# A change to a kernel

A Trainium2 kernel in raw Bass. Each change is traced through the code before it is run; then its result is given, and at the end why.

## The inputs

From the reference program:

~~~python
kernel_name = 'mk_xattn_ffn_d2_seqx_r4_f1dec4'
~~~

The reference program's inputs, by name, type and shape:

~~~text
x: float32 [4, 512, 512]
ctx_1024: float32 [4, 512, 256]
L0_xattn_Wq: float32 [128, 256]
L0_xattn_bq: float32 [128]
L0_xattn_Wk: float32 [128, 256]
L0_xattn_bk: float32 [128]
L0_ffn_gate_cp: float32 [8134]
L0_ffn_up_cp: float32 [8134]
L0_ffn_down_cp: float32 [8134]
L1_xattn_in_proj_w: float32 [512, 256]
L1_xattn_conv_w: float32 [512, 1, 4]
L1_xattn_conv_b: float32 [512]
L1_xattn_x_proj_w: float32 [48, 512]
L1_xattn_dt_proj_w: float32 [512, 16]
L1_xattn_dt_proj_b: float32 [512]
L1_xattn_A_log: float32 [512, 16]
L1_xattn_D: float32 [512]
L1_ffn_gate_kernel: float32 [512, 32]
L1_ffn_gate_proj: float32 [32, 512, 192]
L1_ffn_up_proj: float32 [32, 512, 192]
L1_ffn_down_proj: float32 [32, 192, 512]
~~~

## The kernel

This version passes the check below. Parts that the changes do not touch are left out, as marked.

~~~python
from contextlib import ExitStack
import numpy as np
import concourse.bass as bass
from concourse import mybir
ds = bass.ds
F32 = mybir.dt.float32
F32R = mybir.dt.float32r
F16 = mybir.dt.float16
U8, I32, U32 = mybir.dt.uint8, mybir.dt.int32, mybir.dt.uint32
ALU = mybir.AluOpType
ACT = mybir.ActivationFunctionType
AX = mybir.AxisListType.X
P = 128
NB, L, D = 4, 512, 512
DC = 256
KC = D // P
LT = L // P
NT = NB * LT
# ... lines 19 to 21 left out
NE, M, TOPK = 32, 192, 8
EPS = 1e-5
# ... lines 24 to 31 left out
UNROLL = 8
HALF = UNROLL // 2
AHEAD = UNROLL - 2
NTILE = -(-(NB * L * TOPK // P + NE - 1) // UNROLL) * UNROLL
NMETA = NTILE + UNROLL
NSTEP = NMETA + 2
PADS = 4
NSLOT, NRAW = 4, 2
SPLIT_AHEAD, LOAD_AHEAD = 2, 3
LOADED = 4 * 16
NKEPT = 3 * LT
FIELDS = 8
CODE, EXPERT, SLOT, DRAIN, LOADS, SPLITS, GO, RLOADS = range(FIELDS)
CODE_BITS = 5
# ... lines 46 to 51 stand in the diff
    n = INTER * D
    t = np.linspace(0.0, NCTRL - 1.0, n, dtype=np.float64)
    i = np.clip(np.floor(t).astype(np.int64), 0, NCTRL - 2)
    t0, ia = t[::P], i[::P]
    ib = np.minimum(ia + 1, NCTRL - 2)
    r = (NCTRL - 1.0) / (n - 1)
    cubic = 0.5 * np.array([[0, -1, 2, -1], [2, 0, -5, 3], [0, 1, 4, -3], [0, 0, -1, 1]], np.float64)
    table = np.zeros((KC, 2, 4, 4, INTER))
    taps = np.zeros((KC, 2, 4, INTER), np.int64)
# ... lines 61 to 86 left out
def build(nc, a):
# ... lines 88 to 94 left out
    with ctx:
        X = ctx.enter_context(nc.sbuf_tensor("X", [P, NT, D], F32))
        ident = ctx.enter_context(nc.sbuf_tensor("ident", [P, P], F32))
        negA = ctx.enter_context(nc.sbuf_tensor("negA", [P, KC, NS], F32))
        kept = ctx.enter_context(nc.sbuf_tensor("kept", [P, 2, NKEPT], F32))
        bank = [ctx.enter_context(nc.psum_tensor(f"bank{i}", [P, 512], F32)) for i in range(8)]
# ... lines 101 to 109 left out
        meta = ctx.enter_context(nc.sbuf_tensor("meta", [1, FIELDS, NMETA], I32))
        idx_all = ctx.enter_context(nc.sbuf_tensor("idx_all", [P, NMETA], I32))
        W = Weights(nc, ctx, a)
        block_c(nc, a, X, ident, kept, bank, meta, idx_all, W, y0_d, y1_d, rows_d, joined)
        block_d(nc, a, X, ident, bank, meta, idx_all, W, rows_d, passed)
def mem(nc, s, block_name):
    def sb(name, shape, dt=F32):
        return s.enter_context(nc.sbuf_tensor(f"{block_name}_{name}", shape, dt))
    def sem(name):
        return s.enter_context(nc.semaphore(f"{block_name}_{name}"))
    return sb, sem
def block_a(nc, a, X, ident, negA, kept, bank, powers, first_coef, words, coef_d, dt_d, dtu_d, y0_d, bc_d, passed):
    with ExitStack() as s:
        sb, sem = mem(nc, s, "A")
# ... lines 124 to 139 left out
        pos, ex, one, ln = (sb(n, [P, KC, L]) for n in ("pos", "ex", "one", "ln"))
# ... lines 141 to 145 left out
        ld_r, r_done, c_ps, c_hi, c_lo, coef_out = (sem(n) for n in ("ld_r", "r_done", "c_ps", "c_hi", "c_lo", "coef_out"))
        ld_in, ld_first, ld_x, ld_qk, ld_w, ld_ctx = (sem(n) for n in ("ld_in", "ld_first", "ld_x", "ld_qk", "ld_w", "ld_ctx"))
        qk_ps, qk_sb = sem("qk_ps"), sem("qk_sb")
        in_ps, conv_seed, conv_step, conv_done, u_done = (sem(n) for n in ("in_ps", "conv_seed", "conv_step", "conv_done", "u_done"))
        ln_step, ln_root, xn_done, xT_ps, xT_sb = (sem(n) for n in ("ln_step", "ln_root", "xn_done", "xT_ps", "xT_sb"))
        e_ps, row_max, att_exp, att_inv, att_done = (sem(n) for n in ("e_ps", "row_max", "att_exp", "att_inv", "att_done"))
        aT_ps, aT_act, aT_dve, o_ps, x1_done = (sem(n) for n in ("aT_ps", "aT_act", "aT_dve", "o_ps", "x1_done"))
        xd_ps, xd_hi, xd_lo, xd_sb, dt_ps, dt_abs, dt_pos = (sem(n) for n in ("xd_ps", "xd_hi", "xd_lo", "xd_sb", "dt_ps", "dt_abs", "dt_pos"))
# ... lines 154 to 499 left out
def ln_tile(v, X, t, mv, rstd, out):
    mean, scale = (c.rearrange("p o -> p o") for c in (mv[:, ds(t, 1), 0], rstd[:, ds(t, 1)]))
    return v.tensor_scalar(out, X[:, ds(t, 1), :].rearrange("p o n -> p (o n)"), mean, scale, ALU.subtract, ALU.mult)
def block_b(nc, a, X, ident, negA, kept, bank, hT_hi, hT_lo, coef, words, powers, coef_d, dt_d, dtu_d, bc_d, y0_d, y1_d, passed, joined):
    with ExitStack() as s:
        sb, sem = mem(nc, s, "B")
# ... lines 506 to 510 left out
        NI, NBC, NR, NDU = 3, 3, 4, KC + 1
# ... lines 512 to 515 left out
        spare = dtu[:, NDU - 1, :]
# ... lines 517 to 529 left out
        stats, root, xn_done, tr, hT_first, hT_done = (sem(n) for n in ("stats", "root", "xn_done", "tr", "hT_first", "hT_done"))
# ... lines 531 to 534 left out
        STEPS = NB * NS
# ... lines 536 to 582 left out
        def _(sp):
# ... lines 584 to 605 left out
            steps = {drive_op(s): (s, True) for s in range(STEPS)}
# ... lines 607 to 828 left out
        def _(v):
# ... lines 830 to 961 left out
            late_sums(EARLY[2 * LT:]).then_inc(stats, 1)
            v.wait_ge(stats, 6)
            for t in EARLY:
                i = v.bn_aggr(late_mv[:, t, :], late_st[:, t, :])
            i.then_inc(stats, 1)
            v.wait_ge(stats, 7)
            v.tensor_scalar(kept[:, 0, :], late_mv[:, :, 1], EPS, None, ALU.add).then_inc(stats, 1)
# ... lines 969 to 972 left out
            v.reciprocal(kept[:, 0, :], kept[:, 0, :]).then_inc(stats, 1)
            v.wait_ge(stats, 9)
            v.scalar_tensor_tensor(out=kept[:, 1, :], in0=late_mv[:, :, 0], scalar=-1.0, in1=kept[:, 0, :], op0=ALU.mult, op1=ALU.mult).then_inc(stats, 1)
# ... lines 976 to 1020 left out
def block_c(nc, a, X, ident, kept, bank, meta, idx_all, W, y0_d, y1_d, rows_d, joined):
    with ExitStack() as s:
        sb, sem = mem(nc, s, "C")
        st, mv, rstd, shift = sb("st", [P, LT, 6]), sb("mv", [P, LT, 2]), sb("rstd", [P, LT]), sb("shift", [P, LT])
        st2, mv2, rstd2, shift2 = sb("st2", [P, NT, 6]), sb("mv2", [P, NT, 2]), sb("rstd2", [P, NT]), sb("shift2", [P, NT])
        spare = [t[:, 2:4, :].rearrange("p s n -> p (s n)").bitcast(F32) for t in (W.gu_hi, W.gu_lo)]
        small = [t[:, 2:4, :].rearrange("p s n -> p (s n)").bitcast(F32) for t in (W.d_hi, W.d_lo)]
# ... lines 1028 to 1065 stand in the diff
        ends_done, endsT_ps, past_done, meta_ps, meta_sb, m_step, hot_done, hot_used, stored = (
            sem(n) for n in ("ends_done", "endsT_ps", "past_done", "meta_ps", "meta_sb", "m_step", "hot_done", "hot_used", "stored"))
# ... lines 1068 to 1074 stand in the diff
            def load_y(b):
                sp.dma_start(y[b % 2], y0_d[b]).then_inc(ld_y[b % 2], 16)
            def store_rows(b):
                sp.wait_ge(row_done, 4 * b + 4)
                sp.dma_start(rows_d[b * L:(b + 1) * L, 0:D].rearrange("(t p) n -> p t n", p=P), row[b % 2][:, :, :]).then_inc(row_out[b % 2], 16)
            def store_share(b):
                sp.wait_ge(share_done, b + 1)
                sp.wait_ge(ids_done, 1)
                sp.dma_start(rows_d[b * L:(b + 1) * L, D:ROW].rearrange("(t p) n -> p t n", p=P), share[:, LT * b:LT * b + LT, :]).then_inc(stored, 16)
            def store_x(b):
# ... lines 1085 to 1097 stand in the diff
            store_x(1)
            store_rows(0)
            sp.wait_ge(W.ld, LOADED)
            W.load(sp, 1, 1)
            sp.wait_ge(ld_c, 16 * len(consts))
# ... lines 1103 to 1110 stand in the diff
            sp.dma_start(rows_d[NB * L:NB * L + PADS * P, D:ROW].rearrange("(t p) n -> p t n", p=P), share[:, NT:NT + PADS, :]).then_inc(stored, 16)
            for b in range(NB):
                store_share(b)
            sp.wait_ge(stored, 16 * (3 + 2 * NB))
            for i in range(2):
                sp.wait_ge(row_out[i], 16 * (NB // 2))
            for e in range(SPLIT_AHEAD, LOAD_AHEAD):
                sp.wait_ge(W.gu_split, e - NRAW + 1)
                sp.wait_ge(W.d_split, e - NRAW + 1)
                W.load(sp, e, e % NRAW)
            sp.wait_ge(W.ld, LOADED * LOAD_AHEAD)
# ... lines 1122 to 1172 stand in the diff
            for t in range(LT):
                i = v.bn_stats(st[:, t, :], X[:, NT - LT + t, :])
            i.then_inc(stats, 1)
            v.wait_ge(stats, 1)
            for t in range(LT):
                i = v.bn_aggr(mv[:, t, :], st[:, t, :])
            i.then_inc(stats, 1)
            v.wait_ge(stats, 2)
            v.tensor_scalar(rstd[:, :], mv[:, :, 1], EPS, None, ALU.add).then_inc(stats, 1)
            v.wait_ge(stats, 3)
            nr, nl = [0], [0]
            def ln_next(i):
                nl[0] += 1
                i.then_inc(ln_step, 1)
                v.wait_ge(ln_step, nl[0])
            def step(i):
                nr[0] += 1
                i.then_inc(r_step, 1)
                v.wait_ge(r_step, nr[0])
# ... lines 1192 to 1195 left out
            def one(t):
                return t[:, :].rearrange("p (t o) -> p t o", o=1).broadcast_to([P, LT, NE])
            def add(b):
                for t in range(LT):
                    v.wait_ge(yT_ps, 4 * b + t + 1)
                    v.tensor_tensor(X[:, LT * b + t, :], bank[t][:, :], X[:, LT * b + t, :], ALU.add).then_inc(x2_done, 1)
            def variance(b):
                for t in range(LT):
                    v.wait_ge(x2_done, 4 * b + t + 1)
                    i = v.bn_stats(st2[:, LT * b + t, :], X[:, LT * b + t, :])
# ... lines 1206 to 1251 stand in the diff
            gate(1)
            add(0)
            variance(0)
            add(1)
            gate(2)
# ... lines 1257 to 1274 stand in the diff
            ranked = bank[7][:, :].rearrange("p (t e) -> p t e", t=NT)
            step(v.tensor_scalar(need_i[:, :], total, P - 1.0, None, ALU.add))
            step(v.tensor_scalar(need_s[:, :], need_i[:, :], 7, None, ALU.logical_shift_right))
            step(v.tensor_scalar(need[:, :], need_s[:, :], 1.0, None, ALU.max))
            v.tensor_tensor_scan(ends[:, :], ones_f[:, :], need[:, :], 0.0, ALU.mult, ALU.add).then_inc(ends_done, 1)
            v.wait_ge(ends_done, 1)
# ... lines 1281 to 1309 stand in the diff
            ln_next(v.tensor_scalar(i0, sc, UNROLL - 1.0, None, ALU.add))
            ln_next(v.tensor_scalar(i1, i0, 3, 4, ALU.logical_shift_right, ALU.logical_shift_left))
            ln_next(v.tensor_scalar(meta[:, RLOADS, 1:NMETA], i1[:, 1:NMETA], 16.0, None, ALU.add))
# ... lines 1313 to 1328 stand in the diff
                    q = LT * b + t
                    at, by = (kept[:, 1, q:q + 1], kept[:, 0, q:q + 1]) if b < NB - 1 else (shift[:, t:t + 1], guess[:, t:t + 1])
                    act.activation(z[b][:, t, :], X[:, q, :], ACT.Silu, bias=at, scale=by).then_inc(z_done, 1)
# ... lines 1332 to 1387 stand in the diff
            act.wait_ge(slots_done, 1)
            for t in range(NT):
                if t >= 2:
# ... lines 1391 to 1435 stand in the diff
                    pe.matmul(bank[7][:, t * NE:(t + 1) * NE], before[:, :], chosen[:, t, :], start=t == 0, stop=t == NT - 1)
                    if t < NT - 1:
                        later = chosen[:, t:t + 1, :].broadcast_to([P, NT - 1 - t, NE])
                        pe.matmul(bank[7][:, (t + 1) * NE:NT * NE], ones[:, :], later, start=False, stop=False)
                    mm = pe.matmul(bank[3][:, 0:NE], ones[:, :], chosen[:, t, :], start=t == 0, stop=t == NT - 1)
                mm.then_inc(rank_ps, 1)
# ... lines 1442 to 1473 stand in the diff
            for t in range(NT):
# ... lines 1475 to 1482 stand in the diff
        sb, sem = mem(nc, ctx, "W")
        self.a = a
        self.raw_gu, self.raw_d = sb("raw_gu", [P, NRAW, KC * GUW]), sb("raw_d", [P, NRAW, 2 * D])
        self.gu_hi, self.gu_lo = (sb(f"gu_{h}", [P, NSLOT, KC * GUW], F32R) for h in ("hi", "lo"))
        self.d_hi, self.d_lo = (sb(f"d_{h}", [P, NSLOT, 2 * D], F32R) for h in ("hi", "lo"))
        self.ld, self.gu_hi_done, self.d_hi_done, self.gu_split, self.d_split, self.cleared = (sem(n) for n in ("ld", "gu_hi_done", "d_hi_done", "gu_split", "d_split", "cleared"))
    def clear(self, v, first):
        return v.memset(self.d_hi[0:P - MR, first:first + 2, D:2 * D].bitcast(F32), 0.0)
# ... lines 1491 to 1495 left out
    def slot(t, i):
        return t[:, ds(i, 1), :].rearrange("p o n -> p (o n)")
    def piece(self, sp, e, i, n):
        raw, name, half = (self.raw_gu, "wgu", KC * GUW // 2) if n < 2 else (self.raw_d, "wd", D)
        cols = slice(n % 2 * half, n % 2 * half + half)
        sp.dma_start(self.slot(raw, i)[:, cols], self.a[name][ds(e, 1), :, cols].rearrange("o p n -> p (o n)")).then_inc(self.ld, 16)
# ... lines 1502 to 1504 left out
def block_d(nc, a, X, ident, bank, meta, idx_all, W, rows_d, passed):
    with ExitStack() as s:
        sb, sem = mem(nc, s, "D")
# ... lines 1508 to 1516 left out
        tokens_done, spans_ps, d_step, drains_done = (sem(n) for n in ("tokens_done", "spans_ps", "d_step", "drains_done"))
        pT, piT, pgu, py = bank[0], [bank[1], bank[7]], [bank[2], bank[3]], [bank[4], bank[5]]
        ld_rows = [sem(f"ld_rows{i}") for i in range(UNROLL)]
        added = [sem(f"added{i}") for i in range(4)]
        indexed = sem("indexed")
        xT_ps, xT_first, xT_sb, gu_ps, sil_done, inner_done, iT_ps, iT_first, iT_sb, y_ps, y_sb = (
            sem(n) for n in ("xT_ps", "xT_first", "xT_sb", "gu_ps", "sil_done", "inner_done", "iT_ps", "iT_first", "iT_sb", "y_ps", "y_sb"))
        block = s.enter_context(nc.Block())
        slot = W.slot
# ... lines 1526 to 1536 left out
        def _(sp):
# ... lines 1538 to 1540 left out
            with sp.Fori(0, NTILE // UNROLL) as q:
                with sp.If(field(sp, GO, q * UNROLL, 1) > 0):
                    fetch(sp, loads, LOADS, q * UNROLL)
                    to_load = [held(sp, r, 1) for r in loads]
                    for i in range(UNROLL):
                        t = q * UNROLL + i
                        with sp.If(to_load[i] > 0):
                            e = field(sp, EXPERT, t, NE - 1 - LOAD_AHEAD)
                            sp.wait_ge(W.gu_split, e + (LOAD_AHEAD - NRAW + 1))
                            sp.sem_inc(passed)
                            sp.wait_ge(W.d_split, e + (LOAD_AHEAD - NRAW + 1))
                            sp.sem_inc(passed)
                            raw = ring(sp, e, LOAD_AHEAD, NRAW)
                            for n in range(4):
                                sp.wait_ge(W.ld, (e + LOAD_AHEAD) * LOADED + 16 * n)
# ... lines 1556 to 1563 left out
        def _(pe):
            def turn_rows(i):
                for k in range(KC):
                    mm = pe.transpose(pT[:, k * P:(k + 1) * P], rows[i][:, k * P:(k + 1) * P], ident[:, :])
                mm.then_inc(xT_ps, 1)
# ... lines 1569 to 1610 left out
            with pe.Fori(0, NTILE // UNROLL) as q:
                with pe.If(held(pe, go, 1) > 0):
# ... lines 1613 to 1617 left out
                    for i in range(UNROLL):
# ... lines 1619 to 1630 left out
                        first, last = slice(0, P), slice(P, 2 * P)
# ... lines 1632 to 1640 left out
        def _(act):
# ... lines 1642 to 1647 left out
            def split_gate_up(e1):
                act.wait_ge(W.ld, (e1 + SPLIT_AHEAD) * LOADED)
                act.sem_inc(passed)
                raw, buf = ring(act, e1, SPLIT_AHEAD - 1, NRAW), ring(act, e1, SPLIT_AHEAD - 1, NSLOT)
                act.activation(slot(W.gu_hi, buf), slot(W.raw_gu, raw), ACT.Copy).then_inc(W.gu_hi_done, 1)
            def split_down(e1):
                raw, buf = ring(act, e1, SPLIT_AHEAD - 1, NRAW), ring(act, e1, SPLIT_AHEAD - 1, NSLOT)
                W.split_down_hi(act, raw, buf).then_inc(W.d_hi_done, 1)
# ... lines 1656 to 1683 left out
        def _(v):
            def weigh(tile, i, row, col):
# ... lines 1686 to 1688 left out
                def twice(t):
# ... lines 1690 to 1709 left out
            def step(i):
                nd[0] += 1
                i.then_inc(d_step, 1)
                v.wait_ge(d_step, nd[0])
# ... lines 1714 to 1734 left out
            with v.Fori(0, NTILE // HALF) as q:
                with v.If((held(v, codes[0], CODE_GU * SECOND * SECOND - 1) & CODE_GO) > 0):
                    code = [held(v, r, CODE_GU * SECOND * SECOND - 1) for r in codes]
                    for i in range(HALF):
                        t = q * HALF + i
                        with v.If(code[i] > CODE_GU * SECOND - 1):
                            e1 = v.snap((code[i] >> (GU_BITS + SECOND_BITS)) & (SECOND - 1), min_val=1, max_val=NE - SPLIT_AHEAD)
                            raw, buf = ring(v, e1, SPLIT_AHEAD - 1, NRAW), ring(v, e1, SPLIT_AHEAD - 1, NSLOT)
                            v.wait_ge(W.d_hi_done, e1 + SPLIT_AHEAD)
                            v.sem_inc(passed)
                            v.tensor_tensor(slot(W.d_lo, buf), slot(W.raw_d, raw), slot(W.d_hi, buf), ALU.subtract).then_inc(W.d_split, 1)
                        with v.If((code[i] & (CODE_GU * (SECOND - 1))) > 0):
                            e1 = v.snap((code[i] >> GU_BITS) & (SECOND - 1), min_val=1, max_val=NE - SPLIT_AHEAD)
                            raw, buf = ring(v, e1, SPLIT_AHEAD - 1, NRAW), ring(v, e1, SPLIT_AHEAD - 1, NSLOT)
                            v.wait_ge(W.gu_hi_done, e1 + SPLIT_AHEAD)
                            v.sem_inc(passed)
                            v.tensor_tensor(slot(W.gu_lo, buf), slot(W.raw_gu, raw), slot(W.gu_hi, buf), ALU.subtract).then_inc(W.gu_split, 1)
# ... lines 1752 to 1757 left out
        def _(g):
# ... lines 1759 to 1774 left out
            fetch(g, drains, DRAIN, 0)
            with g.Fori(0, NTILE // UNROLL) as q:
                with g.If(held(g, go, 1) > 0):
                    to_drain = [held(g, r, 1) for r in drains]
                    for i in range(UNROLL):
# ... lines 1780 to 1782 left out
                        if i == HALF:
                            fetch(g, drains, DRAIN, q * UNROLL + UNROLL)
# ... lines 1785 to 1799 left out
def kernel(**inputs):
# ... lines 1801 to 1817 left out
    tiles = np.arange(NMETA, dtype=np.float32)
    arrays = {
# ... lines 1820 to 1830 left out
        "taps_gate": windows(x["L0_ffn_gate_cp"]), "taps_up": windows(x["L0_ffn_up_cp"]),
        "taps_down": windows(x["L0_ffn_down_cp"]).reshape(-1, D, 4).transpose(0, 2, 1).reshape(-1, INTER),
        "gk": chunked(x["L1_ffn_gate_kernel"]),
        "wgu": gu, "wd": down,
        "tok": np.arange(1, NB * L + 1, dtype=np.float32).reshape(NT, P).T[:, None, :] * np.array([1, 2], np.float32)[:, None],
# ... lines 1836 to 1842 stand in the diff
    }
    nc = bacc.Bacc("TRN2", target_bir_lowering=False, num_devices=1)
    a, sent = {}, {}
    for name, v in arrays.items():
        sent[f"in_{name}"] = np.ascontiguousarray(v)
        a[name] = nc.dram_tensor(f"in_{name}", v.shape, mybir.dt.from_np(v.dtype), kind="ExternalInput").ap()
    a["out"] = nc.dram_tensor("out_x", (NB * L + PADS * P, D), F32, kind="ExternalOutput").ap()
    build(nc, a)
    return run(nc, [sent], core_ids=[0]).results[0]["out_x"][:NB * L].reshape(NB, L, D)
~~~

## The check

Each version is built for the chip and then run in the instruction-level simulator with its race detector on. The run must end, and the outputs must be finite and agree with the reference within bounds. A version can fail by a data race, a semaphore race, a deadlock, NaN or inf, wrong values, a read of memory that it has not written, or a refusal by the build. The simulator fills memory that was never written with NaN and refuses most reads of bytes that still belong to an earlier tile.

## Change 1, to the kernel above

~~~diff
--- before.py
+++ after.py
@@ -46,6 +46,7 @@
 CODE_SHARE = 1 << CODE_BITS
 SECOND_BITS = CODE_BITS + 1
 SECOND = 1 << SECOND_BITS
+TAKEN = 1 << 15
 RSQRT_SEED = float(0x5F3759DF)
 CODE_GO, CODE_GU, GU_BITS = CODE_SHARE, 2 * CODE_SHARE, CODE_BITS + 1
 def spline_constants():
@@ -1028,38 +1029,46 @@
         z = [sb(f"z{i}", [P, LT, L])[:, :, :] for i in range(2)] + [small[n].rearrange("p (t l) -> p t l", t=LT) for n in (1, 0)]
         y = [t[:, 0:LT * L].rearrange("p (t l) -> p t l", t=LT) for t in spare]
         HOT_END = LT * L + TOPK * NSTEP // 2
-        hot_t = [t[:, LT * L:HOT_END].bitcast(F16).rearrange("p (k n) -> p k n", k=TOPK) for t in spare]
+        HOT_V = TOPK // 2
+        hot_t = [t[:, LT * L:HOT_END].bitcast(F16) for t in spare]
+        hot_tv = [t[:, 0:HOT_V * NSTEP].rearrange("p (n k) -> p n k", k=HOT_V) for t in hot_t]
+        hot_ta = [t[:, HOT_V * NSTEP:TOPK * NSTEP].rearrange("p (k n) -> p k n", n=NSTEP) for t in hot_t]
         tau, past = (spare[0][0:NE, HOT_END + n * NMETA:HOT_END + (n + 1) * NMETA] for n in range(2))
         tau0 = spare[1][0:1, HOT_END:HOT_END + NMETA]
-        ev, sc, dd, f0, f1, i0, i1 = (small[0][0:1, n * NMETA:(n + 1) * NMETA] for n in range(7))
-        i0, i1 = i0.bitcast(I32), i1.bitcast(I32)
+        ev, sc, dd, n0, n1, i0, i1 = (small[0][0:1, n * NMETA:(n + 1) * NMETA] for n in range(7))
+        n0, n1, i0, i1 = (t.bitcast(I32) for t in (n0, n1, i0, i1))
         row = [sb(f"row{i}", [P, LT, D]) for i in range(2)]
         share = sb("share", [P, NT + PADS, NE + 1])
         gk, hT = sb("gk", [P, KC, NE]), sb("hT", [P, LT, D])
+        per_row, eps = sb("per_row", [P, P]), sb("eps", [P, 1])
         before, ones, ones_f = sb("before", [P, P], F16), sb("ones", [P, P], F16), sb("ones_f", [P, NE])
         pad, tok, padm, tok_id = sb("pad", [P, D]), sb("tok", [P, 2, NT]), sb("padm", [P, NMETA]), sb("tok_id", [P, NT + PADS], I32)
         neg_tf, twice = sb("neg_tf", [P, NT * TOPK]), sb("twice", [P, NMETA])
         guess, part = sb("guess", [P, LT]), sb("part", [P, LT])
         iota_s, iota_t = sb("iota_s", [P, P], F16), sb("iota_t", [P, NSTEP], F16)
-        lg, ex, pr, rest = (sb(n, [P, LT, NE]) for n in ("logit", "expo", "prob", "rest"))
-        mx, sm, inv, tsum, tinv = (sb(n, [P, LT]) for n in ("mx", "sm", "inv", "tsum", "tinv"))
+        lg, ex = ([sb(f"{n}{b}", [P, LT, NE]) for b in range(NB)] for n in ("logit", "expo"))
+        rest = sb("rest", [P, LT, NE])
+        mx, tsum, tinv = (sb(n, [P, LT]) for n in ("mx", "tsum", "tinv"))
         top, top_place = sb("top", [P, LT, TOPK]), sb("top_place", [P, NT, TOPK])
         chosen, place = sb("chosen", [P, NT, NE], F16), sb("place", [P, NT, NE])
         need_i, need_s = sb("need_i", [P, NE], I32), sb("need_s", [P, NE], I32)
         need, ends, base = sb("need", [P, NE]), sb("ends", [P, NE]), sb("base", [P, NE])
         slot_i, slot_s, slot_t = (sb(n, [P, NT * TOPK], I32) for n in ("slot_i", "slot_s", "slot_t"))
-        sf, tf = sb("sf", [P, NT * TOPK]), sb("tf", [P, NT * TOPK])
-        hot_s = [sb(f"hot_s{i}", [P, TOPK, P], F16) for i in range(2)]
-        HOT_V = 2
+        sf, tf = (sb(n, [P, NT, TOPK], F16) for n in ("sf", "tf"))
+        hot_s = [sb(f"hot_s{i}", [P, P, TOPK], F16) for i in range(2)]
+        free = [z[i].rearrange("p t l -> p (t l)").bitcast(F16) for i in range(2)]
+        wide_s = free[0][:, 0:P * TOPK].rearrange("p (n k) -> p n k", k=TOPK)
+        wide_t = free[0][:, P * TOPK:P * TOPK + NSTEP * HOT_V].rearrange("p (n k) -> p n k", k=HOT_V)
+        same = [free[1][:, i * P * TOPK:(i + 1) * P * TOPK].rearrange("p (n k) -> p n k", k=TOPK) for i in range(2)]
         padded = sb("padded", [P, NMETA])
+        steps = sb("steps", [P, NMETA + 1])
         ends_c, need_c = sb("ends_c", [NE, 1]), sb("need_c", [NE, 1])
-        lgT = sb("lgT", [NE, L])
-        ids_done, lgT_done = sem("ids_done"), sem("lgT_done")
+        ids_done, ld_gk, mean_ps, gk_done = (sem(n) for n in ("ids_done", "ld_gk", "mean_ps", "gk_done"))
         slots_done, hot_a_done = sem("slots_done"), sem("hot_a_done")
         ld_y, ld_c = [sem(f"ld_y{i}") for i in range(2)], sem("ld_c")
-        stats, z_done, g0_done, g_done, yT_ps, x2_done = (sem(n) for n in ("stats", "z_done", "g0_done", "g_done", "yT_ps", "x2_done"))
-        ln_step, ln_var, ln_rooted, ln_done, row_done, h_ps, h_sb, lgT_ps, lg_ps = (
-            sem(n) for n in ("ln_step", "ln_var", "ln_rooted", "ln_done", "row_done", "h_ps", "h_sb", "lgT_ps", "lg_ps"))
+        stats, z_done, g_done, yT_ps, x2_done = (sem(n) for n in ("stats", "z_done", "g_done", "yT_ps", "x2_done"))
+        ln_step, ln_var, ln_rooted, ln_done, row_done, h_ps, h_sb, lg_ps = (
+            sem(n) for n in ("ln_step", "ln_var", "ln_rooted", "ln_done", "row_done", "h_ps", "h_sb", "lg_ps"))
         r_step, r_in, r_exp, chosen_done, share_done, rank_ps = (
             sem(n) for n in ("r_step", "r_in", "r_exp", "chosen_done", "share_done", "rank_ps"))
         row_out = [sem(f"row_out{i}") for i in range(2)]
@@ -1068,7 +1077,7 @@
         block = s.enter_context(nc.Block())
         out = a["out"]
         blank = pad[:, :].rearrange("p (o n) -> p o n", o=1).broadcast_to([P, PADS, D])
-        consts = ((gk[:, :, :], "gk"), (before[:, :], "before"), (ones[:, :], "ones"), (ones_f[:, :], "ones_f"), (pad[:, :], "pad"), (tok[:, :, :], "tok"),
+        consts = ((before[:, :], "before"), (ones[:, :], "ones"), (ones_f[:, :], "ones_f"), (pad[:, :], "pad"), (tok[:, :, :], "tok"),
                   (padm[:, :], "padm"), (tok_id[:, :], "tok_id"), (iota_s[:, :], "iota_s"), (iota_t[:, :], "iota_t"), (tau, "tau"), (tau0, "tau0"))
         @block.sync
         def _(sp):
@@ -1085,13 +1094,14 @@
                 sp.wait_ge(x2_done, 4 * b + 4)
                 sp.dma_start(out[b * L:(b + 1) * L, :].rearrange("(t p) n -> p t n", p=P), X[:, b * LT:(b + 1) * LT, :]).then_inc(stored, 16)
             load_y(0)
+            sp.dma_start(gk[:, :, :], a["gk"]).then_inc(ld_gk, 16)
             load_y(1)
             W.load(sp, 0, 0)
             for dst, name in consts:
                 sp.dma_start(dst, a[name]).then_inc(ld_c, 16)
-            sp.wait_ge(g0_done, 1)
+            sp.wait_ge(g_done, 1)
             load_y(2)
-            sp.wait_ge(g_done, 1)
+            sp.wait_ge(g_done, 2)
             sp.wait_ge(joined, 16 * NB)
             load_y(3)
             store_x(0)
@@ -1103,8 +1113,8 @@
             sp.dma_start(out[NB * L:NB * L + PADS * P, :].rearrange("(t p) n -> p t n", p=P), blank).then_inc(stored, 16)
             store_rows(1)
             store_x(2)
+            store_x(3)
             store_rows(2)
-            store_x(3)
             store_rows(3)
             sp.dma_start(rows_d[NB * L:NB * L + PADS * P, 0:D].rearrange("(t p) n -> p t n", p=P), blank).then_inc(stored, 16)
             sp.wait_ge(ids_done, 1)
@@ -1122,51 +1132,56 @@
         @block.gpsimd
         def _(g):
             W.clear(g, 0).then_inc(W.cleared, 1)
+            g.memset(per_row[:, :], 1.0 / D)
+            g.memset(eps[:, :], EPS)
+            g.memset(meta[:, DRAIN, :], 0)
+            g.memset(meta[:, SPLITS, NMETA - 1:NMETA], 0)
             g.memset(share[:, NT:NT + PADS, :], 0.0).then_inc(m_step, 1)
             g.wait_ge(m_step, 1)
             g.wait_ge(ld_y[0], 16)
             g.dma_start(y0_d[NB - 1], y1_d[NB - 1], accum_op=ALU.add, max_dma_last_dim=4 * KC * L).then_inc(joined, 16)
+            def each(t, n, k):
+                return t.rearrange("p (n o) -> p n o", o=1).broadcast_to([P, n, k])
+            g.wait_ge(W.gu_hi_done, 1)
+            g.tensor_tensor(W.slot(W.gu_lo, 0), W.slot(W.raw_gu, 0), W.slot(W.gu_hi, 0), ALU.subtract).then_inc(W.gu_split, 1)
             g.wait_ge(ld_c, 16 * len(consts))
             g.tensor_copy(share[:, :, NE:NE + 1].bitcast(I32), tok_id[:, :].rearrange("p (t o) -> p t o", o=1)).then_inc(ids_done, 1)
-            g.wait_ge(W.gu_hi_done, 1)
-            g.wait_ge(x2_done, LT + 1)
-            g.tensor_tensor(W.slot(W.gu_lo, 0), W.slot(W.raw_gu, 0), W.slot(W.gu_hi, 0), ALU.subtract).then_inc(W.gu_split, 1)
             g.wait_ge(W.d_hi_done, 1)
-            g.wait_ge(x2_done, 2 * LT + 1)
+            g.wait_ge(g_done, 3)
             g.tensor_tensor(W.slot(W.d_lo, 0), W.slot(W.raw_d, 0), W.slot(W.d_hi, 0), ALU.subtract).then_inc(W.d_split, 1)
+            g.wait_ge(yT_ps, 2 * LT)
+            g.tensor_copy(wide_s[:, :, :], each(iota_s[:, :], P, TOPK))
+            g.tensor_copy(wide_t[:, :, :], each(iota_t[:, :], NSTEP, HOT_V)).then_inc(ids_done, 1)
             n = [1]
             def step(i):
                 n[0] += 1
                 i.then_inc(m_step, 1)
                 g.wait_ge(m_step, n[0])
+            g.wait_ge(past_done, 1)
+            g.tensor_scalar(past, tau, ends_c[:, 0:1], None, ALU.is_ge).then_inc(past_done, 1)
             g.wait_ge(meta_sb, 2)
             step(g.tensor_tensor(dd, tau0, sc, ALU.subtract))
             step(g.tensor_scalar(meta[:, EXPERT, :], ev, float(NE - 1), None, ALU.min))
             step(g.tensor_scalar(meta[:, GO, :], ev, float(NE), None, ALU.is_lt))
-            step(g.tensor_scalar(f0, dd, 0.0, None, ALU.is_equal))
-            step(g.tensor_scalar(meta[:, DRAIN, :], ev, 0.0, None, ALU.mult))
-            step(g.tensor_scalar(f1, ev, float(NE - 1 - LOAD_AHEAD), None, ALU.is_le))
-            step(g.tensor_tensor(f1, f1, f0, ALU.mult))
-            step(g.tensor_scalar(meta[:, LOADS, :], f1, 0.0, None, ALU.add))
-            step(g.tensor_scalar(f1, ev, float(NE - 1 - SPLIT_AHEAD), None, ALU.is_le))
-            step(g.tensor_tensor(f1, f1, f0, ALU.mult))
-            step(g.tensor_scalar(dd, ev, 1.0, None, ALU.add))
-            step(g.tensor_tensor(dd, dd, f1, ALU.mult))
-            step(g.tensor_scalar(f1, dd, float(SECOND), None, ALU.mult))
-            step(g.tensor_scalar(f0, dd, 1.0, None, ALU.mult))
-            step(g.tensor_tensor(f0[:, 1:NMETA], f1[:, 0:NMETA - 1], f0[:, 1:NMETA], ALU.add))
-            step(g.tensor_scalar(meta[:, SPLITS, 0:NMETA - 1], f0[:, 1:NMETA], 0.0, None, ALU.add))
-            step(g.tensor_scalar(meta[:, SPLITS, NMETA - 1:NMETA], f0[:, NMETA - 1:NMETA], 0.0, None, ALU.add))
-            step(g.tensor_scalar(f0, ev, float(NE - 1), None, ALU.min))
-            step(g.tensor_scalar(f1, dd, float(CODE_GU), None, ALU.mult))
-            step(g.tensor_tensor(f0[:, 1:NMETA], f1[:, 0:NMETA - 1], f0[:, 1:NMETA], ALU.add))
-            step(g.tensor_scalar(f1, f1, float(SECOND), None, ALU.mult))
-            step(g.tensor_tensor(f0[:, 3:NMETA], f1[:, 0:NMETA - 3], f0[:, 3:NMETA], ALU.add))
-            rounds = f0[:, 1:NTILE + 1].rearrange("p (r t) -> p r t", t=UNROLL)
-            step(g.tensor_scalar(f1, ev, float(NE), float(CODE_GO), ALU.is_lt, ALU.mult))
-            first = f1[:, 0:NTILE].rearrange("p (r t) -> p r t", t=UNROLL)[:, :, 0:1]
+            step(g.tensor_scalar(n0, dd, 0.0, None, ALU.is_equal))
+            step(g.tensor_scalar(n1, ev, float(NE - 1 - LOAD_AHEAD), None, ALU.is_le))
+            step(g.tensor_tensor(meta[:, LOADS, :], n1, n0, ALU.mult))
+            step(g.tensor_scalar(n1, ev, float(NE - 1 - SPLIT_AHEAD), None, ALU.is_le))
+            step(g.tensor_tensor(n1, n1, n0, ALU.mult))
+            step(g.tensor_scalar(n0, ev, 1.0, None, ALU.add))
+            step(g.tensor_tensor(n0, n0, n1, ALU.mult))
+            step(g.tensor_scalar(n1, n0, SECOND, None, ALU.mult))
+            step(g.tensor_tensor(meta[:, SPLITS, 0:NMETA - 1], n1[:, 0:NMETA - 1], n0[:, 1:NMETA], ALU.add))
+            code = meta[:, CODE, :]
+            step(g.tensor_scalar(code, ev, float(NE - 1), None, ALU.min))
+            step(g.tensor_scalar(n1, n0, CODE_GU, None, ALU.mult))
+            step(g.tensor_tensor(code[:, 1:NMETA], n1[:, 0:NMETA - 1], code[:, 1:NMETA], ALU.add))
+            step(g.tensor_scalar(n1, n1, SECOND, None, ALU.mult))
+            step(g.tensor_tensor(code[:, 3:NMETA], n1[:, 0:NMETA - 3], code[:, 3:NMETA], ALU.add))
+            rounds = code[:, 1:NTILE + 1].rearrange("p (r t) -> p r t", t=UNROLL)
+            step(g.tensor_scalar(n1, ev, float(NE), float(CODE_GO), ALU.is_lt, ALU.mult))
+            first = n1[:, 0:NTILE].rearrange("p (r t) -> p r t", t=UNROLL)[:, :, 0:1]
             step(g.tensor_tensor(rounds, rounds, first.broadcast_to([1, NTILE // UNROLL, UNROLL]), ALU.add))
-            step(g.tensor_scalar(meta[:, CODE, :], f0, 0.0, None, ALU.add))
             g.wait_ge(joined, 16 * NB)
         @block.vector
         def _(v):
@@ -1206,46 +1221,45 @@
                 ln_next(i)
                 for t in range(LT):
                     i = v.bn_aggr(mv2[:, LT * b + t, :], st2[:, LT * b + t, :])
-                ln_next(i)
-                q = slice(LT * b, LT * b + LT)
-                v.tensor_scalar(rstd2[:, q], mv2[:, q, 1], EPS, None, ALU.add).then_inc(ln_var, 1)
+                i.then_inc(ln_var, 1)
             def normal(b):
                 q = slice(LT * b, LT * b + LT)
                 v.wait_ge(ln_rooted, b + 1)
                 ln_next(v.reciprocal(rstd2[:, q], rstd2[:, q]))
                 v.scalar_tensor_tensor(out=shift2[:, q], in0=mv2[:, q, 0], scalar=-1.0, in1=rstd2[:, q], op0=ALU.mult, op1=ALU.mult).then_inc(ln_done, 1)
             def route(b):
-                v.wait_ge(lg_ps, b + 1)
-                logits = bank[6][:, b % 2 * P:b % 2 * P + P].rearrange("p (t e) -> p t e", t=LT)
+                v.wait_ge(lg_ps, LT * b + LT)
+                logits = bank[6 + b % 2][:, 0:P].rearrange("p (t e) -> p t e", t=LT)
                 step(v.tensor_reduce(mx[:, :], logits, AX, ALU.max))
-                v.tensor_tensor(lg[:, :, :], logits, one(mx), ALU.subtract).then_inc(r_in, 1)
+                v.tensor_tensor(lg[b][:, :, :], logits, one(mx), ALU.subtract).then_inc(r_in, 1)
             def choose(b):
                 q = slice(LT * b, LT * b + LT)
                 v.wait_ge(r_exp, b + 1)
-                step(v.tensor_reduce(sm[:, :], ex[:, :, :], AX, ALU.add))
-                step(v.reciprocal(inv[:, :], sm[:, :]))
-                step(v.tensor_tensor(pr[:, :, :], ex[:, :, :], one(inv), ALU.mult))
                 for t in range(LT):
-                    i = v.max(top[:, t, :], pr[:, t, :])
+                    i = v.max(top[:, t, :], ex[b][:, t, :])
                 step(i)
                 for t in range(LT):
-                    i = v.match_replace(rest[:, t, :], top[:, t, :], pr[:, t, :], -1.0)
+                    i = v.match_replace(rest[:, t, :], top[:, t, :], ex[b][:, t, :], -1.0)
                 step(i)
                 v.tensor_scalar(chosen[:, q, :], rest[:, :, :], 0.0, None, ALU.is_lt).then_inc(chosen_done, 1)
+                step(v.tensor_reduce(tsum[:, :], top[:, :, :], AX, ALU.add))
+                step(v.reciprocal(tinv[:, :], tsum[:, :]))
                 v.wait_ge(chosen_done, b + 1)
-                step(v.tensor_tensor(rest[:, :, :], chosen[:, q, :], pr[:, :, :], ALU.mult))
-                step(v.tensor_reduce(tsum[:, :], rest[:, :, :], AX, ALU.add))
-                step(v.reciprocal(tinv[:, :], tsum[:, :]))
+                step(v.tensor_tensor(rest[:, :, :], chosen[:, q, :], ex[b][:, :, :], ALU.mult))
                 v.tensor_tensor(share[:, q, 0:NE], rest[:, :, :], one(tinv), ALU.mult).then_inc(share_done, 1)
             def gate(b):
                 v.wait_ge(z_done, 4 * b + 4)
                 v.wait_ge(ld_y[b % 2], 16 * (b // 2) + 16)
-                v.tensor_tensor(z[b], y[b % 2], z[b], ALU.mult).then_inc(g_done if b else g0_done, 1)
+                v.tensor_tensor(z[b], y[b % 2], z[b], ALU.mult).then_inc(g_done, 1)
             seed = guess[:, :].bitcast(I32)
             step(v.tensor_scalar(seed, rstd[:, :].bitcast(I32), 1, None, ALU.logical_shift_right))
             step(v.tensor_scalar(seed, seed, -1.0, RSQRT_SEED, ALU.mult, ALU.add))
             closer()
             closer()
+            v.wait_ge(ld_gk, 16)
+            v.wait_ge(mean_ps, 1)
+            v.scalar_tensor_tensor(out=gk[:, :, :], in0=bank[7][:, 0:NE].rearrange("p (o e) -> p o e", o=1).broadcast_to([P, KC, NE]), scalar=-1.0,
+                                   in1=gk[:, :, :], op0=ALU.mult, op1=ALU.add).then_inc(gk_done, 1)
             gate(0)
             closer()
             v.scalar_tensor_tensor(out=shift[:, :], in0=mv[:, :, 0], scalar=-1.0, in1=guess[:, :], op0=ALU.mult, op1=ALU.mult).then_inc(stats, 1)
@@ -1257,18 +1271,21 @@
             normal(0)
             variance(1)
             add(2)
+            route(0)
             gate(3)
             normal(1)
             variance(2)
+            route(1)
             add(3)
             normal(2)
             variance(3)
-            route(0)
+            route(2)
             normal(3)
             choose(0)
-            for b in range(1, NB):
-                route(b)
-                choose(b)
+            choose(1)
+            route(3)
+            choose(2)
+            choose(3)
             v.wait_ge(ld_c, 16 * len(consts))
             v.wait_ge(rank_ps, NB)
             total = bank[3][:, 0:NE]
@@ -1281,29 +1298,26 @@
             step(v.tensor_tensor(base[:, :], ends[:, :], need[:, :], ALU.subtract))
             step(v.tensor_scalar(base[:, :], base[:, :], float(P), 1.0, ALU.mult, ALU.add))
             step(v.tensor_tensor(place[:, :, :], ranked, base[:, :].rearrange("p (o e) -> p o e", o=1).broadcast_to([P, NT, NE]), ALU.add))
-            v.wait_ge(endsT_ps, 1)
-            v.tensor_copy(need_c[:, :], bank[1][0:NE, 0:1])
-            step(v.tensor_copy(ends_c[:, :], bank[0][0:NE, 0:1]))
-            v.tensor_scalar(past, tau, ends_c[:, 0:1], None, ALU.is_ge).then_inc(past_done, 1)
-            step(v.tensor_tensor(place[:, :, :], place[:, :, :], chosen[:, :, :], ALU.mult))
             for t in range(NT):
                 i = v.max(top_place[:, t, :], place[:, t, :])
             step(i)
-            step(v.tensor_scalar(slot_i[:, :], top_place[:, :, :].rearrange("p t k -> p (t k)"), -1.0, None, ALU.add))
+            step(v.tensor_scalar(slot_i[:, :], top_place[:, :, :].rearrange("p t k -> p (t k)"), -1.0 - TAKEN, None, ALU.add))
             v.tensor_scalar(slot_s[:, :], slot_i[:, :], P - 1, None, ALU.bitwise_and)
             step(v.tensor_scalar(slot_t[:, :], slot_i[:, :], 7, None, ALU.logical_shift_right))
-            v.tensor_copy(sf[:, :], slot_s[:, :])
-            step(v.tensor_copy(tf[:, :], slot_t[:, :]))
+            v.tensor_copy(sf[:, :, :].rearrange("p t k -> p (t k)"), slot_s[:, :])
             v.tensor_scalar(neg_tf[:, :], slot_t[:, :], -1.0, 0.5, ALU.mult, ALU.add).then_inc(slots_done, 1)
+            step(v.tensor_copy(tf[:, :, :].rearrange("p t k -> p (t k)"), slot_t[:, :]))
+            v.wait_ge(ids_done, 2)
+            def over(t, n):
+                return t.rearrange("p (o k) -> p o k", o=1).broadcast_to([P, n, t.shape[-1]])
             for t in range(NT):
+                nr[0] += 1
+                v.tensor_tensor(same[t % 2][:, :, :], wide_s[:, :, :], over(sf[:, t, :], P), ALU.is_equal).then_inc(r_step, 1)
                 if t >= 2:
                     v.wait_ge(hot_used, t - 1)
-                for k in range(TOPK):
-                    j = t * TOPK + k
-                    i = v.tensor_scalar(hot_s[t % 2][:, k, :], iota_s[:, :], sf[:, j:j + 1], tok[:, int(k < HOT_V), t:t + 1], ALU.is_equal, ALU.mult)
-                    if k < HOT_V:
-                        v.tensor_scalar(hot_t[t % 2][:, k, :], iota_t[:, :], tf[:, j:j + 1], None, ALU.is_ge)
-                i.then_inc(hot_done, 1)
+                v.tensor_tensor(hot_tv[t % 2], wide_t[:, :, :], over(tf[:, t, 0:HOT_V], NSTEP), ALU.is_ge)
+                v.wait_ge(r_step, nr[0])
+                v.tensor_scalar(hot_s[t % 2][:, :, :], same[t % 2][:, :, :], tok[:, 0, t:t + 1], None, ALU.mult).then_inc(hot_done, 1)
             v.wait_ge(meta_sb, 2)
             ln_next(v.tensor_copy(i0, ev))
             ln_next(v.tensor_scalar(meta[:, SLOT, :], i0, NSLOT - 1, None, ALU.bitwise_and))
@@ -1313,16 +1327,18 @@
             ln_next(v.tensor_copy(meta[:, RLOADS, 0:1], i1[:, NMETA - 1:NMETA]))
             v.wait_ge(hot_used, NT)
             halves = place[:, 0:NMETA // NE + 1, :].rearrange("p t e -> p (t e)")[:, 0:NMETA]
-            step(v.tensor_copy(padded[:, :], bank[4][:, 0:NMETA]))
-            step(v.tensor_tensor(twice[:, :], bank[4][:, 1:NMETA + 1], padded[:, :], ALU.subtract))
+            step(v.tensor_copy(steps[:, :], bank[4][:, 0:NMETA + 1]))
+            step(v.scalar_tensor_tensor(out=steps[:, :], in0=bank[5][:, 0:NMETA + 1], scalar=2.0, in1=steps[:, :], op0=ALU.mult, op1=ALU.add))
+            step(v.tensor_tensor(twice[:, :], steps[:, 1:NMETA + 1], steps[:, 0:NMETA], ALU.subtract))
             v.tensor_scalar(halves, twice[:, :], 0.5, -1.0, ALU.mult, ALU.add)
             step(v.scalar_tensor_tensor(out=padded[:, :], in0=twice[:, :], scalar=0.0, in1=padm[:, :], op0=ALU.is_equal, op1=ALU.mult))
             v.tensor_tensor(idx_all[:, :], halves, padded[:, :], ALU.add)
         @block.scalar
         def _(act):
-            def split(e):
+            def split_gate_up(e):
                 act.wait_ge(W.ld, LOADED * (e + 1))
                 act.activation(W.slot(W.gu_hi, e), W.slot(W.raw_gu, e), ACT.Copy).then_inc(W.gu_hi_done, 1)
+            def split_down(e):
                 W.split_down_hi(act, e, e).then_inc(W.d_hi_done, 1)
             def silu(b):
                 for t in range(LT):
@@ -1332,56 +1348,53 @@
             def sqrt(b):
                 act.wait_ge(ln_var, b + 1)
                 q = slice(LT * b, LT * b + LT)
-                act.activation(rstd2[:, q], rstd2[:, q], ACT.Sqrt).then_inc(ln_rooted, 1)
+                act.activation(rstd2[:, q], mv2[:, q, 1], ACT.Sqrt, bias=eps[:, 0:1]).then_inc(ln_rooted, 1)
             def rows(b):
                 act.wait_ge(ln_done, b + 1)
                 if b >= 2:
                     act.wait_ge(row_out[b % 2], 16 * (b // 2))
-                    act.wait_ge(h_ps, LT * (b - 1))
                 for t in range(LT):
                     q = LT * b + t
                     act.activation(row[b % 2][:, t, :], X[:, q, :], ACT.Identity, bias=shift2[:, q:q + 1], scale=rstd2[:, q:q + 1]).then_inc(row_done, 1)
             def hidden(b):
-                if b:
-                    act.wait_ge(lgT_ps, b)
                 for t in range(LT):
+                    if b:
+                        act.wait_ge(lg_ps, LT * (b - 1) + t + 1)
                     act.wait_ge(h_ps, LT * b + t + 1)
                     act.activation(hT[:, t, :], bank[4 + t % 2][:, :], ACT.Copy).then_inc(h_sb, 1)
-            def logits(b):
-                act.wait_ge(lgT_ps, b + 1)
-                if b:
-                    act.wait_ge(lg_ps, b)
-                act.activation(lgT[:, :], bank[7 if b == 0 else b - 1][0:NE, :], ACT.Copy).then_inc(lgT_done, 1)
             def expo(b):
                 act.wait_ge(r_in, b + 1)
-                act.activation(ex[:, :, :], lg[:, :, :], ACT.Exp).then_inc(r_exp, 1)
+                act.wait_ge(ln_done, b + 1)
+                for t in range(LT):
+                    i = act.activation(ex[b][:, t, :], lg[b][:, t, :], ACT.Exp, scale=rstd2[:, LT * b + t:LT * b + t + 1])
+                i.then_inc(r_exp, 1)
             silu(0)
             silu(1)
             silu(2)
             act.wait_ge(stats, 4)
             silu(3)
-            split(0)
+            split_gate_up(0)
+            act.wait_ge(m_step, 1)
+            hidden(0)
+            split_down(0)
             sqrt(0)
+            hidden(1)
             rows(0)
             sqrt(1)
-            hidden(0)
+            hidden(2)
             rows(1)
             sqrt(2)
-            logits(0)
-            hidden(1)
+            hidden(3)
+            sqrt(3)
+            for b in range(NB):
+                expo(b)
             rows(2)
-            sqrt(3)
-            expo(0)
-            logits(1)
-            hidden(2)
+            split_gate_up(1)
+            split_down(1)
             rows(3)
-            expo(1)
-            logits(2)
-            hidden(3)
-            expo(2)
-            logits(3)
-            expo(3)
-            split(1)
+            act.wait_ge(endsT_ps, 1)
+            act.activation(need_c[:, :], bank[1][0:NE, 0:1], ACT.Copy)
+            act.activation(ends_c[:, :], bank[0][0:NE, 0:1], ACT.Copy).then_inc(past_done, 1)
             act.wait_ge(meta_ps, 1)
             act.activation(ev, bank[2][0:1, 0:NMETA], ACT.Copy).then_inc(meta_sb, 1)
             act.activation(sc, bank[3][0:1, 0:NMETA], ACT.Copy).then_inc(meta_sb, 1)
@@ -1391,45 +1404,40 @@
                     act.wait_ge(hot_used, t - 1)
                 for k in range(HOT_V, TOPK):
                     j = t * TOPK + k
-                    i = act.activation(hot_t[t % 2][:, k, :], iota_t[:, :], ACT.Sign, bias=neg_tf[:, j:j + 1])
+                    i = act.activation(hot_ta[t % 2][:, k - HOT_V, :], iota_t[:, :], ACT.Sign, bias=neg_tf[:, j:j + 1])
                 i.then_inc(hot_a_done, 1)
         @block.tensor
         def _(pe):
             def turn_y(b):
-                if b:
-                    pe.wait_ge(g_done, b)
-                else:
-                    pe.wait_ge(g0_done, 1)
+                pe.wait_ge(g_done, b + 1)
                 for t in range(LT):
                     if b:
                         pe.wait_ge(x2_done, LT * (b - 1) + t + 1)
                     for k in range(KC):
                         mm = pe.transpose(bank[t][:, k * P:(k + 1) * P], z[b][:, k, t * P:(t + 1) * P], ident[:, :])
                     mm.then_inc(yT_ps, 1)
-            def turn_rows(b):
+            def turn_x(b, t):
+                pe.wait_ge(x2_done, LT * b + t + 1)
+                if b or t >= 2:
+                    pe.wait_ge(h_sb, LT * b + t - 1)
+                for k in range(KC):
+                    mm = pe.transpose(bank[4 + t % 2][:, k * P:(k + 1) * P], X[:, LT * b + t, k * P:(k + 1) * P], ident[:, :])
+                mm.then_inc(h_ps, 1)
+            def logits(b, t):
+                pe.wait_ge(h_sb, LT * b + t + 1)
+                if b >= 2 and t == 0:
+                    pe.wait_ge(r_in, b - 1)
+                for k in range(KC):
+                    mm = pe.matmul(bank[6 + b % 2][:, t * NE:(t + 1) * NE], hT[:, t, k * P:(k + 1) * P], gk[:, k, :],
+                                   start=k == 0, stop=k == KC - 1)
+                mm.then_inc(lg_ps, 1)
+            def batch(b):
+                turn_x(b, 0)
+                turn_x(b, 1)
                 for t in range(LT):
-                    pe.wait_ge(row_done, LT * b + t + 1)
-                    if t >= 2:
-                        pe.wait_ge(h_sb, LT * b + t - 1)
-                    elif b:
-                        pe.wait_ge(h_sb, LT * b)
-                    for k in range(KC):
-                        mm = pe.transpose(bank[4 + t % 2][:, k * P:(k + 1) * P], row[b % 2][:, t, k * P:(k + 1) * P], ident[:, :])
-                    mm.then_inc(h_ps, 1)
-            def logits(b):
-                pe.wait_ge(h_sb, LT * b + LT)
-                if b:
-                    pe.wait_ge(x2_done, NT)
-                for k in range(KC):
-                    mm = pe.matmul(bank[7 if b == 0 else b - 1][0:NE, :], gk[:, k, :], hT[:, :, k * P:(k + 1) * P], start=k == 0, stop=k == KC - 1)
-                mm.then_inc(lgT_ps, 1)
-            def logits_back(b):
-                if b >= 2:
-                    pe.wait_ge(r_in, b - 1)
-                pe.wait_ge(lgT_done, b + 1)
-                for t in range(LT):
-                    mm = pe.transpose(bank[6][:, b % 2 * P + t * NE:b % 2 * P + (t + 1) * NE], lgT[:, t * P:(t + 1) * P], ident[0:NE, 0:NE])
-                mm.then_inc(lg_ps, 1)
+                    logits(b, t)
+                    if t + 2 < LT:
+                        turn_x(b, t + 2)
             def ranks(b):
                 pe.wait_ge(chosen_done, b + 1)
                 for t in range(LT * b, LT * b + LT):
@@ -1442,32 +1450,29 @@
             def keep_busy(n):
                 for i in range(n):
                     pe.matmul(bank[5][:, 0:P], ident[:, :], ident[:, :], start=True, stop=True)
+            pe.wait_ge(ld_gk, 16)
+            pe.wait_ge(m_step, 1)
+            for k in range(KC):
+                mm = pe.matmul(bank[7][:, 0:NE], per_row[:, :], gk[:, k, :], start=k == 0, stop=k == KC - 1)
+            mm.then_inc(mean_ps, 1)
             turn_y(0)
             turn_y(1)
             keep_busy(8)
+            pe.wait_ge(gk_done, 1)
+            batch(0)
+            batch(1)
             turn_y(2)
-            turn_rows(0)
+            batch(2)
             turn_y(3)
+            batch(3)
             pe.wait_ge(ld_c, 16 * len(consts))
-            logits(0)
-            turn_rows(1)
-            logits_back(0)
-            logits(1)
-            turn_rows(2)
-            logits_back(1)
-            ranks(0)
-            logits(2)
-            turn_rows(3)
-            logits_back(2)
-            ranks(1)
-            logits(3)
-            logits_back(3)
-            ranks(2)
-            ranks(3)
+            pe.wait_ge(r_in, NB)
+            for b in range(NB):
+                ranks(b)
             pe.wait_ge(ends_done, 1)
             pe.transpose(bank[0][0:NE, 0:P], ends[:, :], ident[:, :])
             pe.transpose(bank[1][0:NE, 0:P], need[:, :], ident[:, :]).then_inc(endsT_ps, 1)
-            pe.wait_ge(past_done, 1)
+            pe.wait_ge(past_done, 2)
             pe.matmul(bank[2][0:1, 0:NMETA], ones_f[0:NE, 0:1], past, start=True, stop=True)
             pe.matmul(bank[3][0:1, 0:NMETA], need_c[:, :], past, start=True, stop=True).then_inc(meta_ps, 1)
             pe.wait_ge(h_sb, NT)
@@ -1475,8 +1480,9 @@
                 pe.wait_ge(hot_done, t + 1)
                 pe.wait_ge(hot_a_done, t + 1)
                 for k in range(TOPK):
-                    mm = pe.matmul(bank[4][:, 0:NSTEP], hot_s[t % 2][:, k, :], hot_t[t % 2][:, k, :],
-                                   start=t == 0 and k == 0, stop=t == NT - 1 and k == TOPK - 1)
+                    tiles = hot_tv[t % 2][:, :, k] if k < HOT_V else hot_ta[t % 2][:, k - HOT_V, :]
+                    mm = pe.matmul(bank[5 if k < HOT_V else 4][:, 0:NSTEP], hot_s[t % 2][:, :, k], tiles,
+                                   start=t == 0 and k % HOT_V == 0, stop=t == NT - 1 and k % HOT_V == HOT_V - 1)
                 mm.then_inc(hot_used, 1)
 class Weights:
     def __init__(self, nc, ctx, a):
@@ -1836,7 +1842,7 @@
         "tok_id": np.arange(NB * L + PADS * P, dtype=np.int32).reshape(NT + PADS, P).T,
         "padm": NB * L + 1 + np.arange(P, dtype=np.float32)[:, None] + P * (np.arange(NMETA, dtype=np.float32) % PADS)[None],
         "iota_s": np.tile(np.arange(P, dtype=np.float16), (P, 1)), "iota_t": np.tile(np.arange(-1, NSTEP - 1, dtype=np.float16), (P, 1)),
-        "before": np.triu(np.ones((P, P), np.float16), 1), "ones": np.ones((P, P), np.float16), "ones_f": np.ones((P, NE), np.float32),
+        "before": np.triu(np.ones((P, P), np.float16), 1) + np.float16(TAKEN) * np.eye(P, dtype=np.float16), "ones": np.ones((P, P), np.float16), "ones_f": np.ones((P, NE), np.float32),
         "pad": np.zeros((P, D), np.float32),
         "tau": np.tile(tiles, (NE, 1)), "tau0": tiles[None],
         "ident": np.eye(P, dtype=np.float32), "table": table, "select": select, "powers": powers, "masks": masks.view(np.int32),
~~~

### Trace

1. Hunks in order.
- `TAKEN = 1 << 15` is added.
- Buffers: `hot_t` is split into `hot_tv` and `hot_ta`; `n0`, `n1` are I32; `per_row`, `eps`, `steps` are new; `lg`, `ex` are per batch; `sf`, `tf` are F16; `wide_s`, `wide_t` alias `z[0]`, and `same` aliases `z[1]`. New semaphores are `ld_gk`, `mean_ps`, `gk_done`; `g0_done` merges into `g_done`.
- SP: `gk` loads on `ld_gk`; the `g_done` waits become 1 and 2; `store_x(3)` moves ahead of `store_rows(2)`.
- GpSimd: new memsets, earlier splits, `wide_*` copies, the `past` compare, integer meta arithmetic.
- Vector: `route` reads banks 6/7, `gk` is centred from bank 7, the order changes, the hot loop is new, and `steps` comes from banks 4 and 5.
- Scalar: Sqrt takes the `eps` bias, Exp takes a scale, the order changes, `need_c`/`ends_c` are copied here.
- PE: mean matmul into bank 7, `turn_x`, `logits`, `batch`, hot matmuls into banks 4/5.
- Host: `before` gains 32768 on its diagonal.

2. Does the `g_done` merge hold? `gate(b)` brings it to b+1. `load_y(2)` overwrites `y[0]` after `g_done` 1, `load_y(3)` overwrites `y[1]` after 2, and `turn_y(b)` waits b+1. The numbers match.

3. Is there a cycle? PE order: mean, `turn_y(0)`, `turn_y(1)`, `batch(0)`, `batch(1)`, `turn_y(2)`, `batch(2)`, `turn_y(3)`, `batch(3)`. Vector order: `add(0)`, `variance(0)`, `add(1)`, `gate(2)`, `normal(0)`, `variance(1)`, `add(2)`, `route(0)`, `gate(3)`.
- `add(2)` needs `turn_y(2)`, hence `batch(1)`, hence `hidden(1)`. Scalar reaches it after `sqrt(0)` (`ln_var` 1) and `split_down(0)`, both available.
- `silu(3)` needs `stats` 4, raised just after `gate(0)`.
- `logits(2,0)` waits `r_in` 1, given by `route(0)` after `add(2)`. `logits(3,0)` waits `r_in` 2, and `route(1)` precedes `add(3)`.
- `normal(2)` needs `sqrt(2)`, after `hidden(2)` and `batch(2)`. `normal(3)` needs `sqrt(3)`, after `hidden(3)`; `batch(3)` needs `add(3)`, already issued.
- `expo(3)` waits `r_in` 4; `route(3)` follows `choose(1)`, which needs only `r_exp` 2.
- `split_gate_up(1)` needs `W.ld` 128; SP issues that load after `store_rows(0)`. No cycle appears.

4. Banks 4/5 in `batch`. `turn_x(b,t)` waits `h_sb` ≥ 4b+t−1, the copy two tiles back from the same bank: (0,2) waits 1, (1,0) waits 3, (3,3) waits 14. `hidden(b)` rewrites `hT[:, t]` after `lg_ps` 4(b−1)+t+1, the matmul that read it. Both reuses are covered.

5. Banks 6/7. The mean matmul in bank 7 is read by Vector after `mean_ps`, and `gk` is rewritten only then; `pe.wait_ge(gk_done, 1)` precedes `batch(1)`. `route(b)` waits `lg_ps` 4b+4, the whole batch. `ranks` starts after `r_in` 4. Each `start=k == 0` opens a group after the previous one closed, and clears bits rather than data. `mx` is rewritten by the next `route` with stepped instructions between. No overlap here.

6. Does `ranks` write bank 3 too early? The removed `logits` held `pe.wait_ge(x2_done, NT)`; `turn_x(3,3)` now waits `x2_done` 16.

7. Aliases of `z`. `g.wait_ge(yT_ps, 2 * LT)` places the `wide_*` writes after `turn_y(0)` and `turn_y(1)` read `z[0]`, `z[1]`. With NTILE 160, NSTEP 170: 1024+680 and 2048 F16 elements fit in 4096. Vector waits `ids_done` 2. That semaphore has two increments from one engine, and SP waits 1 for the first; only `wide_t` carries the second, and `wide_s` precedes it on the same partitions and queue. The Trainium skill, "GPSIMD Engine Reference", states that each core works through its own 16 partitions, so `wide_t` completing covers `wide_s` core by core.

8. `same[t % 2]` is rewritten at t+2 with no wait on the `tensor_scalar` that read it at t. Two Vector instructions and an `r_step` wait for t+1 lie between, on the same in-order queue. `hot_s` and `hot_tv` writes follow `hot_used` t−1. `sf` precedes `step(tf copy)`.

9. Memsets. `per_row`, `eps`, `meta[:, DRAIN]` precede the `share` memset that raises `m_step` 1; PE and Scalar both wait for it. `m_step` cannot pass 1 before `meta_sb` 2. The `d_lo` slot 0 write is separate from slots 2:4 that hold `z[2]`, `z[3]`.

10. `past_done`: Scalar raises 1 after both copies, GpSimd raises 2, PE waits 2. `tau` is covered by GpSimd's `ld_c` wait. `n0`, `n1` lie in `small[0]` = `z[3]`, long consumed by `meta_sb` 2.

11. Values of routing. Centring `gk` over D removes the mean term, and Exp scaled by `rstd2` gives normalised logits minus their maximum. `before` with 32768 on the diagonal is exact in F16; chosen places exceed 32768 and unchosen stay at most about 20481 + count, so `max` picks the eight chosen, and −1−TAKEN restores the slot.

12. Values of `steps`. `hot_s` holds id `tok[:, 0]` = n for every k. Bank 5 sums n·[τ ≥ tile], bank 4 sums n·sign. The difference of neighbours is 2n for both after `scalar=2.0`; `halves` gives n−1. n ≤ 2048 is exact in F16. Bank 5 starts at (t 0, k 0) and bank 4 at (t 0, k 4). Columns read, 0:169, lie within 170 written. `pe.wait_ge(h_sb, NT)` frees both banks.

13. Are the new GpSimd operands legal? `g.tensor_tensor(meta[:, LOADS, :], n1, n0, ALU.mult)` and `n1*n0`, `n0*n1` are int32 multiplies on Pool. The Trainium skill describes the all-int32 add as native and does not say about multiply. `tensor_scalar(n1, n0, SECOND, ...)` passes an integer immediate with int32 input. The largest code, 30·64·64, is exact in fp32. Legality of these stays an open build risk. `past` takes an SBUF pointer scalar on 32 partitions, with no PSUM operand. The strided F16 `hot_s[:, :, k]` as stationary operand has step 8, inside the stated column-step range.

14. `SPLITS[NMETA−1]` becomes 0 and `SPLITS[j]` = 64·n0[j] + n0[j+1], as before for j < 167. `code` is updated in place under `step`.

15. Removed wait `h_ps` in `rows`: PE no longer reads `row`, so `row_out` suffices. `rstd2[q]` is read by `expo` after `ln_done` b+1, which follows the stepped reciprocal. Space grows by six tiles of 512 B, plus `per_row`, `eps` and `steps`, less `lgT` (2 KiB), `sm`, `inv` and half of `sf` and `tf`; the total cannot be formed.

16. Weighing. No certain fault is found. The riskiest new access is the reuse of `z[0]`/`z[1]` as `wide_*` and `same`, ordered by `g.wait_ge(yT_ps, 2 * LT)` and `v.wait_ge(ids_done, 2)`. Open risks, in order met: refusal of the int32 Pool multiplies, then the detector's treatment of the `same` rewrite and of the writes that ride on a later instruction's increment. The forecast is a pass.

Verdict before the run: it passes the check (chance of passing: 62 in 100).

### Result

The version passed the check. It also gave the right result on a Trainium2 chip.

## Why change 1 passed

A near version failed with a data race:

~~~text
PsumBankConflict: PSUM bank conflict (core 0): DVE READ(bank6) and the earlier PE WRITE(bank6) both use PSUM bank 6, partitions 0-31, and nothing orders them: the earlier instruction is PE instruction #2516 and engine DVE is only synchronized with PE instructions through #2488.
Prior Instruction I-8610 :  PE Matmult out=[dt.float32@bank6_set+448:[[512, 128], [1, 32]]] in=[dt.float32@C_gk_set+96:[[128, 128], [1, 32]], dt.float32@C_hT_set+1408:[[2048, 128], [1, 128]]] start_tensor_calc=False stop_tensor_calc=True tile_size=(128, 128) tile_position=(0, 0)  update:S[C_lg_ps]++1
[cut]
~~~

From that version to this one:

~~~diff
--- before.py
+++ after.py
@@ -1230,5 +1230,5 @@
             def route(b):
                 v.wait_ge(lg_ps, LT * b + LT)
-                logits = bank[6][:, b * P:b * P + P].rearrange("p (t e) -> p t e", t=LT)
+                logits = bank[6 + b % 2][:, 0:P].rearrange("p (t e) -> p t e", t=LT)
                 step(v.tensor_reduce(mx[:, :], logits, AX, ALU.max))
                 v.tensor_tensor(lg[b][:, :, :], logits, one(mx), ALU.subtract).then_inc(r_in, 1)
@@ -1272,12 +1272,13 @@
             variance(1)
             add(2)
+            route(0)
             gate(3)
             normal(1)
             variance(2)
+            route(1)
             add(3)
             normal(2)
             variance(3)
-            for b in range(NB - 1):
-                route(b)
+            route(2)
             normal(3)
             choose(0)
@@ -1425,6 +1426,8 @@
             def logits(b, t):
                 pe.wait_ge(h_sb, LT * b + t + 1)
+                if b >= 2 and t == 0:
+                    pe.wait_ge(r_in, b - 1)
                 for k in range(KC):
-                    mm = pe.matmul(bank[6][:, b * P + t * NE:b * P + (t + 1) * NE], hT[:, t, k * P:(k + 1) * P], gk[:, k, :],
+                    mm = pe.matmul(bank[6 + b % 2][:, t * NE:(t + 1) * NE], hT[:, t, k * P:(k + 1) * P], gk[:, k, :],
                                    start=k == 0, stop=k == KC - 1)
                 mm.then_inc(lg_ps, 1)
@@ -1464,4 +1467,5 @@
             batch(3)
             pe.wait_ge(ld_c, 16 * len(consts))
+            pe.wait_ge(r_in, NB)
             for b in range(NB):
                 ranks(b)
~~~

The weakest place is the new logits path, where PE writes PSUM batch after batch while Vector reads an earlier batch. The deciding rule is in the Trainium skill, "PSUM — Partial Sum Buffer": two engines on one bank and quadrant at once collide even at different columns, so the guard goes by bank.

The near version kept all four batches in `bank[6]`. The write in the message, `bank6_set+448`, is column 3·128 + 2·32, which is `logits(3, 2)` and raises `lg_ps` to 15. The reader is one of `route(0)`, `route(1)` and `route(2)`, since `route(3)` waits for 16; they ran after `variance(3)` and waited for `lg_ps` 4, 8 and 12 only. The columns differ, but the bank is the same.

This version uses `bank[6 + b % 2]`, so the batch being written and the batch before it sit in different banks. Reuse two batches later is held by `pe.wait_ge(r_in, b - 1)`: batch 2 waits for `route(0)`, batch 3 for `route(1)`. `r_in` rides on the `tensor_tensor`, the last read of the bank in `route`. `route(0)` and `route(1)` moved earlier, so PE meets these waits without a cycle. Bank 7 also takes `ranks`, which `pe.wait_ge(r_in, NB)` holds until `route(3)` has read it. The near version on a chip is not run.

The trace in hindsight. Steps 3 and 5 decided it: the `r_in` waits of `logits(2,0)`, `logits(3,0)` and `ranks`.

Step 8 is false in "Two Vector instructions": three lie between the read of `same[t % 2]` and its rewrite, namely the `same`, `hot_tv` and `hot_s` writes of t+1.

Step 15 is false in "six tiles of 512 B": `lg` and `ex` gain six, but `pr` is removed, so the net is five.

Step 3 placed `stats` 4 and `W.ld` 128 on partly left-out lines (`closer`, `W.load`).

The pass settles the doubts of step 16: the int32 Pool multiplies build, and the detector accepts the `same` rewrite. The chip run gave right values.

To carry over. When matmul outputs for several batches are packed into PSUM while another engine reads earlier ones, check each read against every PE write to the same bank, not the same columns. Find the wait that holds the next write to a bank until its last read has completed.
